# A change to a kernel

A Trainium2 kernel in raw Bass. Each change is traced through the code before it is run; then its result is given, and at the end why.

## The inputs

From the reference program:

~~~python
kernel_name = 'mk_decoder_postln_d1_seqx_r8_3b9038'
~~~

The reference program's inputs, by name, type and shape:

~~~text
x: float32 [4, 256, 256]
itok_BxS_13_99985: int32 [4, 256]
ctx_2048: float32 [4, 256, 256]
L0_attn_Wq: float32 [64, 256]
L0_attn_Wk: float32 [64, 256]
L0_attn_Wv: float32 [256, 256]
L0_attn_Wo: float32 [256, 256]
L0_ffn_Wr: float32 [256, 4]
L0_ffn_br: float32 [4]
L0_ffn_Wg: float32 [4, 256, 1024]
L0_ffn_Wu: float32 [4, 256, 1024]
L0_ffn_Wd: float32 [4, 1024, 256]
~~~

## The kernel

This version passes the check below. Parts that the changes do not touch are left out, as marked.

~~~python
from contextlib import ExitStack
import numpy as np
import concourse.bass as bass
from concourse import mybir
ALU = mybir.AluOpType
ACT = mybir.ActivationFunctionType
AX = mybir.AxisListType
F32 = mybir.dt.float32
F32R = mybir.dt.float32r
BF16 = mybir.dt.bfloat16
I32 = mybir.dt.int32
P = 128
D = 256
DK = D // P
BATCH, SEQ = 4, 256
TOKENS = BATCH * SEQ
CHUNKS = TOKENS // P
RANK = 64
E = 4
# ... lines 20 to 23 left out
FQ = F // NQ
T = (TOKENS + E * (P - 1)) // P
EPS = 1e-5
FAR = float(1 << 20)
TOK0 = 1024
TOK_SCALE = -2.0 ** 100
NO_TOKEN = 2.0 ** 126
LOW, HIGH = -3e38, 3e38
# ... lines 32 to 38 stand in the diff
CHUNK = GU + (FQ // P) * D
# ... lines 40 to 48 stand in the diff
ADDED_BY_PE = (T - 2, T - 1)
GROUP_OF = {t: n for n, (a, b) in enumerate(GROUPS) for t in range(a, b)}
GROUP_ENDING = {b - 1: n for n, (a, b) in enumerate(GROUPS)}
def route_kernel(nc, aw, xT_in, x_in, ids_in, wr_in, br_in, ctx_in, ctxn_in, wffn_in, out):
    scr1 = nc.dram_tensor("x1_sorted", (T * P, ROW), F32).ap()
    scr2 = nc.dram_tensor("x2_sorted", (BLOCKS2 * P, ROW), F32).ap()
    with ExitStack() as ctx:
        def sb(name, shape, dt=F32):
            return ctx.enter_context(nc.sbuf_tensor(name, shape, dt))
        def sem(name):
            return ctx.enter_context(nc.semaphore(name))
# ... lines 60 to 64 left out
        arena = sb("arena", [P, 7936])
        rows = sb("rows", [P, T, ROW])
        buf = sb("buf", [P, T, ROW])
# ... lines 68 to 70 left out
        ones_f = sb("ones_f", [P, P])
# ... lines 72 to 79 left out
        padrow = sb("padrow", [P, ROW])
        ident = sb("ident", [P, P])
        below = sb("below", [P, P], BF16)
        ones = sb("ones", [P, P], BF16)
        ids = sb("ids", [P, CHUNKS], I32)
        wr = sb("wr", [P, DK, E])
        br = sb("br", [1, E])
        one_row = sb("one_row", [1, P])
        tile_no = sb("tile_no", [P, T])
# ... lines 89 to 96 stand in the diff
        ge1 = sb("ge1", [P, E + 1, CHUNKS])
        m1 = sb("m1", [P, CHUNKS, E], BF16)
        m1cum = sb("m1cum", [P, CHUNKS + 1, E], BF16)
        pos1 = sb("pos1", [P, CHUNKS, E])
        key1 = sb("key1", [P, CHUNKS])
# ... lines 102 to 108 stand in the diff
        choice = sb("choice", [P, T, E + 2])
        run = sb("run", [P, T, E + 2])
        at_max = sb("at_max", [P, T, E + 2])
        tok_abs = sb("tok_abs", [P, T])
        whole = sb("whole", [P, BLOCKS])
        nth = sb("nth", [P, BLOCKS])
        flags = sb("flags", [P, 3, BLOCKS])
        count3 = sb("count3", [P, 3, BLOCKS])
# ... lines 117 to 124 stand in the diff
        row2 = sb("row2", [P, T], I32)
        outidx = sb("outidx", [P, T], I32)
# ... lines 127 to 129 left out
        stats = sb("stats", [P, 2, 6])
# ... lines 131 to 150 left out
        aT = carve(2 * 2 * SEQ).rearrange("p (b j i) -> p b j i", b=2, j=2)
        qk = carve(2 * 2 * SEQ).rearrange("p (b w i) -> p b w i", b=2, w=2)[0:RANK]
# ... lines 153 to 158 stand in the diff
        ctx_f = phase2[:, 0:CTX]
        ctx4 = ctx_f.rearrange("p (e k n) -> p e k n", e=E, k=DK)
# ... lines 161 to 165 left out
            return xr[:, o:o + D]
        bank = [ctx.enter_context(nc.psum_tensor(f"bank{i}", [P, 512], F32)) for i in range(8)]
# ... lines 168 to 184 stand in the diff
        wvo_done, wvo_copied = sem("wvo_done"), sem("wvo_copied")
        m1_ready, r1_done, route1 = sem("m1_ready"), sem("r1_done"), sem("route1")
        qk_done, z_done, s_done, t_done, o_done = (sem(n) for n in ("qk_done", "z_done", "s_done", "t_done", "o_done"))
        qk_copied, z_copied, exp_done, aT_copied = (sem(n) for n in ("qk_copied", "z_copied", "exp_done", "aT_copied"))
        negmax_ready, o_read = sem("negmax_ready"), sem("o_read")
        var_ready, rstd_ready, row_ready = sem("var_ready"), sem("rstd_ready"), sem("row_ready")
        split_hi, split_lo, split_lo_dve = sem("split_hi"), sem("split_lo"), sem("split_lo_dve")
        dve_step = sem("dve_step")
        x_done, xhi_done, xlo_done, g_done = (sem(n) for n in ("x_done", "xhi_done", "xlo_done", "g_done"))
        silu_done, h_done, ht_done, hhi_done, hlo_done = (
            sem(n) for n in ("silu_done", "h_done", "ht_done", "hhi_done", "hlo_done"))
        y_done, y_read = sem("y_done"), sem("y_read")
        d_ctxn = sem("d_ctxn")
        br_done, wrc_ready, m_done, router = (
            sem(n) for n in ("br_done", "wrc_ready", "m_done", "router"))
        mT_done, mT_copied = sem("mT_done"), sem("mT_copied")
        aggr_ready, x1_copied, h1_copied = sem("aggr_ready"), sem("x1_copied"), sem("h1_copied")
        ve2_ready, rstd2_ready = sem("ve2_ready"), sem("rstd2_ready")
        tok_ready, tok_moved = sem("tok_ready"), sem("tok_moved")
        y_evicted = sem("y_evicted")
        nmr2_ready = sem("nmr2_ready")
# ... lines 206 to 212 stand in the diff
        PIECES = CHUNK // PIECE
        LO_BY_DVE = [9, 10, 11, 4, 5, 6, 7, 8]
# ... lines 215 to 246 left out
        assert sum(ACT_SPLITS) == Q_PIECES
        share = [0, 1, 1, 2, 1, 2, 1, 2, 1, 1, 0]
        assert sum(share) == Q_PIECES and len(share) == T
# ... lines 250 to 256 stand in the diff
        def _(sp):
            xT_rows = xT_in.rearrange("p (k n) -> p k n", k=DK)
            def load_chunk(n):
                if n > BESIDE:
                    wait_los_of(sp, n - SLOTS if n > BESIDE + SLOTS else n - SLOTS - 1)
                sp.dma_start(stage[:, slot(n), :], wffn_in[n]).then_inc(d_chunk[slot(n)], 16)
            def load_beside():
                for i in range(PIECES):
                    sp.dma_start(beside[i], wffn_in[BESIDE][:, i * PIECE:(i + 1) * PIECE]).then_inc(d_beside, 16)
            sp.dma_start(awt[:, 0:QKW], aw[:, 0:QKW]).then_inc(d_aqk, 16)
            sp.dma_start(xT[:, :, 0:SEQ], xT_rows[:, :, 0:SEQ]).then_inc(d_xT0, 16)
            sp.dma_start(awt[:, QKW:], aw[:, QKW:]).then_inc(d_avo, 16)
            sp.dma_start(xT[:, :, SEQ:], xT_rows[:, :, SEQ:]).then_inc(d_xT, 16)
            load_chunk(0)
            sp.dma_start(buf[:, 0:CHUNKS, 0:D], x_in.rearrange("p (c d) -> p c d", c=CHUNKS)).then_inc(d_x, 16)
            sp.wait_ge(pad_ready, 1)
            sp.dma_start(scr1[WHOLE1 * P:T * P, :].rearrange("(p r) c -> p r c", p=P),
                         padrow[:].unsqueeze(1).broadcast_to([P, T - WHOLE1, ROW])).then_inc(d_init1, 16)
            load_chunk(1)
            sp.dma_start(ctxn, ctxn_in.rearrange("p (e k f) -> p e k f", e=E, k=DK)).then_inc(d_ctxn, 16)
# ... lines 277 to 285 stand in the diff
            for t in range(EARLY):
                sorted_rows(t)
# ... lines 288 to 295 stand in the diff
                return sp.value_load(row2[0:1, t:t + 1], min_val=0, max_val=(BLOCKS2 - 1) * P)
            def routed_row(t, r):
# ... lines 298 to 310 stand in the diff
            for n in range(E + SLOTS, NQ * E):
                load_chunk(n)
            sp.wait_ge(d_out, 16 * T)
        @block.gpsimd
        def _(pool):
            def const(ins):
                ins.then_inc(consts, 1)
                const.n += 1
# ... lines 319 to 331 left out
            const(g.iota(tile_no[:], pattern=[[1, T]], base=0, channel_multiplier=0,
                         allow_small_or_imprecise_dtypes=True))
            const(g.iota(tile_no1[:], pattern=[[1, T]], base=1, channel_multiplier=0,
                         allow_small_or_imprecise_dtypes=True))
            const(g.iota(begins[:], pattern=[[REGION, E], [P, CHUNKS]], base=0, channel_multiplier=0,
                         allow_small_or_imprecise_dtypes=True))
            const(g.iota(ends[:], pattern=[[REGION, E], [P, CHUNKS]], base=P, channel_multiplier=0,
# ... lines 339 to 352 stand in the diff
                                  pattern=[[1, P]], channel_multiplier=-1))
            const(g.iota(buf[:, 0:CHUNKS, TOK], pattern=[[P, CHUNKS]], base=TOK0, channel_multiplier=1,
                         allow_small_or_imprecise_dtypes=True))
            assert const.n == CONSTS
            pool.wait_ge(consts, CONSTS)
            g.memset(cap[:, :, 0:1], LOW).then_inc(tok_ready, 1)
            g.tensor_scalar(out=buf[:, 0:CHUNKS, TOK], in0=buf[:, 0:CHUNKS, TOK], scalar1=TOK_SCALE, scalar2=None,
                            op0=ALU.mult).then_inc(tok_ready, 1)
            def split(k):
                _, _, src, hi, lo = all_pieces[k]
                pool.wait_ge(split_hi, k + 1)
                g.tensor_tensor(out=lo, in0=src, in1=hi.bitcast(F32), op=ALU.subtract).then_inc(split_lo, 1)
# ... lines 365 to 368 left out
            def scatter1(c):
                pool.wait_ge(row_ready, c + 1)
                g.indirect_dma_start(out=scr1, out_offset=bass.IndirectOffsetOnAxis(ap=slot1[:, c:c + 1], axis=0),
                                     in_=buf[:, c, :], in_offset=None, bounds_check=T * P - 1,
                                     oob_is_err=False).then_inc(d_scat1[c // (2 * SORTED)], 16)
# ... lines 374 to 385 left out
            def move_tokens():
                for t in range(T):
                    pool.wait_ge(d_rows[t], 16)
                g.tensor_copy(choice[:, :, E + 1], rows[:, :, TOK]).then_inc(tok_moved, 1)
                g.tensor_copy(buf[:, :, TOK], rows[:, :, TOK]).then_inc(tok_moved, 1)
            def root2(n):
                a, b = GROUPS[n]
                pool.wait_ge(ve2_ready, n + 1)
                g.tensor_tensor(out=rstd2[:, a:b], in0=ve2[:, a:b], in1=mhalf[:, a:b],
                                op=ALU.pow).then_inc(rstd2_ready, 1)
            def scatter2(t):
                pool.wait_ge(slot_ready, GROUP_OF[t] + 1)
# ... lines 398 to 419 stand in the diff
                    if q < NQ - 1:
                        for k in quarter_pieces(q + 1, t):
                            split(k)
            root(LN3, 0, 0)
            for t in range(T):
# ... lines 425 to 427 left out
                g.indirect_dma_start(out=out, out_offset=bass.IndirectOffsetOnAxis(ap=outidx[:, t:t + 1], axis=0),
                                     in_=buf[:, t, 0:D], in_offset=None, bounds_check=TOKENS - 1,
                                     oob_is_err=False).then_inc(d_out, 16)
        @block.tensor
        def _(pe):
# ... lines 433 to 438 left out
            def idle_products(n):
                for _ in range(n):
                    mm(bank[2][:, :].rearrange("p (a b) -> p a b", a=4), ones[:], idle_rhs, start=True, stop=True)
# ... lines 442 to 585 left out
            def down(t):
                if t >= 2:
                    pe.wait_ge(y_read, t - 1)
# ... lines 589 to 593 left out
                for k in range(DK):
                    last = mm(pY[t % 2][:, 0:D + E], h1T[t % 2][:, k * P:(k + 1) * P],
                              ctx_f[:, bass.ds(off + (k * CW + E), D + E)],
                              start=k == 0 and t not in ADDED_BY_PE, stop=k == DK - 1)
                last.then_inc(y_done, 1)
            def rank(n):
                a, b = GROUPS[n]
# ... lines 601 to 611 stand in the diff
            pe.wait_ge(route1, 1)
            mm(pR[:, :, :], ones[:], base8[:], start=True, stop=False, skip_group_check=True)
            pe.wait_ge(o_read, CHUNKS)
            tx(0)
            for i in range(T + 2):
                if i + 1 < EARLY or EARLY < i + 1 < T:
                    tx(i + 1)
                if i < T:
                    up(i)
                if i + 1 == EARLY:
# ... lines 622 to 634 stand in the diff
                    pe.wait_ge(xlo_done, t - 1)
                for k in range(DK):
                    last = tr(fX[t % 2][:, k * P:(k + 1) * P], rows[:, t, k * P:(k + 1) * P], ident[:])
                last.then_inc(x_done, 1)
            def w_off(j):
                t = items[j][1]
                offs[j] = pe.value_load(off2[0:1, t:t + 1], min_val=0, max_val=(E - 1) * CHUNK)
                return offs[j]
            def fup(j):
                q, t = items[j]
                off = w_off(j)
                if t == 0:
                    if q == 0:
                        pe.wait_ge(split_lo_dve, len(LO_BY_DVE))
                    pe.wait_ge(split_lo, (q + 1) * Q_PIECES - len(LO_BY_DVE))
                if q == 0:
                    pe.wait_ge(xlo_done, t + 1)
                if j >= 2:
                    pe.wait_ge(h_done, T + j - 1)
                for k in range(DK):
                    w = bass.ds(off + ((q % 2) * E * CHUNK + k * 2 * FQ), 2 * FQ)
                    last = split_mm(fA[j % 2][:, :], x2s(t, 0)[:, k * P:(k + 1) * P], x2s(t, 1)[:, k * P:(k + 1) * P],
                                    w_hi[:, w], w_lo[:, w], k == 0, k == DK - 1)
                last.then_inc(g_done, 1)
            def fth(j):
                pe.wait_ge(h_done, T + j + 1)
                if j >= 2:
                    pe.wait_ge(hlo_done, j - 1)
                for k in range(FQ // P):
                    last = tr(fH[j % 2][:, k * P:(k + 1) * P], hid[:, (T + j) % 2, k * P:(k + 1) * P], ident[:])
                last.then_inc(ht_done, 1)
            def fdown(j):
                q, t = items[j]
                pe.wait_ge(hlo_done, j + 1)
                if j >= 2:
                    pe.wait_ge(y_read, T + j - 1)
                b = j % 2
                off = offs.pop(j)
                for k in range(FQ // P):
                    w = bass.ds(off + ((q % 2) * E * CHUNK + GU + k * D), D)
                    last = split_mm(fY[j % 2][:, 0:D], hT[:, b, 0, k * P:(k + 1) * P], hT[:, b, 1, k * P:(k + 1) * P],
                                    w_hi[:, w], w_lo[:, w], k == 0, k == FQ // P - 1)
# ... lines 677 to 703 stand in the diff
            act.dma_start(ids[:], ids_in).then_inc(d_ids, 16)
            act.dma_start(wr[:], wr_in.rearrange("p (k n) -> p k n", k=DK)).then_inc(d_wr, 16)
# ... lines 706 to 790 left out
            def h1copy(t):
                act.wait_ge(ht_done, t + 1)
                if t >= 2:
                    act.wait_ge(y_done, t - 1)
                a(h1T[t % 2], pH[:, 0:D], ACT.Copy).then_inc(h1_copied, 1)
            def norm2(t):
                act.wait_ge(nmr2_ready, GROUP_OF[t] + 1)
                a(buf[:, t, 0:D], buf[:, t, 0:D], ACT.Identity, bias=nmr2[:, t:t + 1],
                  scale=rstd2[:, t:t + 1]).then_inc(x2_ready, 1)
# ... lines 800 to 825 stand in the diff
            def fsilu(j):
                act.wait_ge(g_done, T + j + 1)
                act.wait_ge(h_done, T + j - 1)
                a(gate[:, (T + j) % 2, :], fA[j % 2][:, 0:FQ], ACT.Silu).then_inc(silu_done, 1)
            def fhhi(j):
                act.wait_ge(ht_done, T + j + 1)
                act.wait_ge(y_done, T + j - 1)
                a(hT[:, j % 2, 0, :], fH[j % 2][:, 0:FQ], ACT.Copy).then_inc(hhi_done, 1)
            def norm_row(t):
                act.wait_ge(nmr_ready, t + 1)
# ... lines 836 to 851 stand in the diff
                    if 1 <= i <= len(items):
                        fhhi(i - 1)
                t = i - 4 - (len(items) - T)
                if t >= 0:
                    norm_row(t)
                if i < len(items):
                    q, t = items[i]
# ... lines 859 to 865 left out
        def _(dve):
            v = nc.vector
            steps = [0]
            def step(ins):
                steps[0] += 1
                ins.then_inc(dve_step, 1)
                dve.wait_ge(dve_step, steps[0])
            def per_block(counts):
                return counts.unsqueeze(2).broadcast_to([P, E, CHUNKS])
            def by_expert(row):
                return row.rearrange("p (e c) -> p e c", e=E)
            def running(out, flags):
                step(v.tensor_tensor_scan(out=out, data0=ones32[:, 0:flags.shape[1]], data1=flags, initial=0.0,
                                          op0=ALU.mult, op1=ALU.add))
            def early_flags(counts):
                step(v.tensor_tensor(out=by_expert(whole[:]), in0=per_block(counts), in1=ends[:], op=ALU.is_ge))
                running(nth[:], whole[:])
# ... lines 883 to 907 left out
            def maxes(b):
                dve.wait_ge(s_done, b + 1)
                v.tensor_reduce(out=negmax[:, b % 2, :], in_=pS[b % 2][:, :].rearrange("p (i j) -> p i j", i=2),
                                axis=AX.X, op=ALU.max, negate=True).then_inc(negmax_ready, 1)
# ... lines 912 to 951 left out
            def row_moments(b, i):
                c = 2 * b + i
                row = buf[:, c, 0:D]
# ... lines 955 to 961 left out
            def row_norm(b, i):
                dve.wait_ge(rstd_ready, LN1 + 2 * b + i + 1)
                row = buf[:, 2 * b + i, 0:D]
                v.scalar_tensor_tensor(out=row, in0=row, scalar=mv[:, b % 2, i, 0:1],
                                       in1=rstd[:, b % 2, i:i + 1].broadcast_to([P, D]),
                                       op0=ALU.subtract, op1=ALU.mult).then_inc(row_ready, 1)
# ... lines 968 to 979 left out
            def hidden(t):
                dve.wait_ge(silu_done, t + 1)
                if t >= 2:
# ... lines 983 to 1004 stand in the diff
                if n == 0:
                    dve.wait_ge(tok_moved, 1)
                    dve.wait_ge(tok_ready, 2)
                dve.wait_ge(rstd2_ready, n + 1)
                v.scalar_tensor_tensor(out=nmr2[:, a:b], in0=mv2[:, a:b, 0], scalar=-1.0, in1=rstd2[:, a:b],
                                       op0=ALU.mult, op1=ALU.mult).then_inc(nmr2_ready, 1)
                for t in range(a, b):
                    v.scalar_tensor_tensor(out=choice[:, t, 1:E + 1], in0=buf[:, t, LOG:LOG + E], scalar=rstd2[:, t:t + 1],
                                           in1=br_all[:], op0=ALU.mult, op1=ALU.add).then_inc(logit_ready, 1)
                dve.wait_ge(logit_ready, b)
                step(v.tensor_tensor_scan(out=run[:, a:b, :].rearrange("p t e -> p (t e)"),
                                          data0=cap[:, 0:w, :].rearrange("p t e -> p (t e)"),
                                          data1=choice[:, a:b, :].rearrange("p t e -> p (t e)"),
                                          initial=LOW, op0=ALU.min, op1=ALU.max))
                step(v.tensor_tensor(out=at_max[:, a:b, :], in0=run[:, a:b, :],
                                     in1=run[:, a:b, E + 1:E + 2].broadcast_to([P, w, E + 2]), op=ALU.is_equal))
                v.tensor_tensor(out=m2[:, a:b, :], in0=at_max[:, a:b, 1:E + 2], in1=at_max[:, a:b, 0:E + 1],
                                op=ALU.subtract).then_inc(mask_ready, 1)
            def place(n):
                a, b = GROUPS[n]
                dve.wait_ge(mask_ready, n + 1)
                dve.wait_ge(r_done, n + 1)
# ... lines 1027 to 1057 stand in the diff
                                op=ALU.subtract).then_inc(xlo_done, 1)
            def low_part(k):
                _, _, src, hi, lo = all_pieces[k]
                dve.wait_ge(split_hi, k + 1)
                v.tensor_tensor(out=lo, in0=src, in1=hi.bitcast(F32), op=ALU.subtract).then_inc(split_lo_dve, 1)
# ... lines 1063 to 1091 stand in the diff
                v.tensor_tensor(out=hid[:, (T + j) % 2, :], in0=fA[j % 2][:, FQ:2 * FQ], in1=gate[:, (T + j) % 2, :],
                                op=ALU.mult).then_inc(h_done, 1)
            def fhlo(j):
                dve.wait_ge(hhi_done, j + 1)
                v.tensor_tensor(out=hT[:, j % 2, 1, :], in0=fH[j % 2][:, 0:FQ],
                                in1=hT[:, j % 2, 0, :].bitcast(F32), op=ALU.subtract).then_inc(hlo_done, 1)
            def fsum(j):
                q, t = items[j]
                dve.wait_ge(y_done, T + j + 1)
                if q == 0:
                    v.tensor_copy(acc[:, t, :], fY[j % 2][:, 0:D]).then_inc(y_read, 1)
                elif q < NQ - 1:
                    v.tensor_tensor(out=acc[:, t, :], in0=fY[j % 2][:, 0:D], in1=acc[:, t, :],
                                    op=ALU.add).then_inc(y_read, 1)
                if q == NQ - 2:
                    dve.wait_ge(y_read, T + j + 1)
                    step(v.scalar_tensor_tensor(out=acc[:, t, :], in0=acc[:, t, :], scalar=topw[:, t:t + 1],
                                                in1=rows[:, t, 0:D], op0=ALU.mult, op1=ALU.add))
# ... lines 1110 to 1125 left out
            def finish(t):
                dve.wait_ge(y_done, T + len(items) - T + t + 1)
                r = buf[:, t, 0:D]
                v.scalar_tensor_tensor(out=r, in0=fY[(len(items) - T + t) % 2][:, 0:D], scalar=topw[:, t:t + 1],
                                       in1=acc[:, t, :], op0=ALU.mult, op1=ALU.add).then_inc(y_read, 1)
                dve.wait_ge(y_read, len(items) + t + 1)
                step(v.bn_stats(stats[:, t % 2, :], r))
                step(v.bn_aggr(mv[:, t % 2, 0, :], stats[:, t % 2, :]))
                variance_eps(t % 2, 0).then_inc(var_ready, 1)
            def finish_norm(t):
                dve.wait_ge(rstd_ready, LN3 + t + 1)
                if t >= 2:
# ... lines 1138 to 1158 stand in the diff
                    gates()
                if i - 2 >= 3 * T and i - 2 < len(items):
# ... lines 1161 to 1199 left out
~~~

## The check

Each version is built for the chip and then run in the instruction-level simulator with its race detector on. The run must end, and the outputs must be finite and agree with the reference within bounds. A version can fail by a data race, a semaphore race, a deadlock, NaN or inf, wrong values, a read of memory that it has not written, or a refusal by the build. The simulator fills memory that was never written with NaN and refuses most reads of bytes that still belong to an earlier tile.

## Change 1, to the kernel above

~~~diff
--- before.py
+++ after.py
@@ -32,7 +32,7 @@
 LOG, TOK, RSTD, ROW = D, D + E, D + E + 1, 264
 XL = D + E
 QKW = DK * 2 * RANK
-REGION = TOKENS
+REGION = TOKENS + P
 BLOCKS2 = E * (REGION // P) + 1
 PIECE = 512
 GU = DK * 2 * FQ
@@ -40,9 +40,9 @@
 SLOTS = 3
 CW = E + D + E
 EARLY = 3
-LATE = T - EARLY
+MIDDLE = EARLY + 1
 SORTED = BATCH - 1
-ROUTED = 7
+ROUTED = (7, 9, 11)
 WHOLE1 = -(-(TOKENS - E * (P - 1)) // P)
 BLOCKS = E * CHUNKS
 GROUPS = [(0, 3), (3, 5), (5, 7), (7, 9), (9, 11)]
@@ -89,8 +89,10 @@
         begins = sb("begins", [P, E, CHUNKS])
         ends = sb("ends", [P, E, CHUNKS])
         expert_of = sb("expert_of", [P, BLOCKS])
-        expert_from = sb("expert_from", [P, E - 1])
         tile_no1 = sb("tile_no1", [P, T])
+        row_step = sb("row_step", [P, E, CHUNKS])
+        off_step = sb("off_step", [P, E, CHUNKS])
+        pad_from = sb("pad_from", [P, E], I32)
         ones32 = sb("ones32", [P, 3 * BLOCKS])
         mhalf = sb("mhalf", [P, T])
         idf = sb("idf", [P, CHUNKS])
@@ -102,7 +104,7 @@
         moved = sb("moved", [P, CHUNKS])
         slot1 = sb("slot1", [P, CHUNKS], I32)
         m2 = sb("m2", [P, T, E + 1], BF16)
-        base8 = sb("base8", [P, T + 2, E + 1], BF16)
+        base8 = sb("base8", [P, T + 3, E + 1], BF16)
         pos2 = sb("pos2", [P, T, E + 1])
         slot2 = sb("slot2", [P, T], I32)
         cap = sb("cap", [P, 3, E + 2])
@@ -117,8 +119,7 @@
         slot_of = sb("slot_of", [P, BLOCKS])
         shift = sb("shift", [P, BLOCKS + 1])
         step_of = sb("step_of", [P, BLOCKS])
-        block_no = sb("block_no", [P, T])
-        past = sb("past", [P, T, E - 1])
+        taken = sb("taken", [P, BLOCKS])
         expert = sb("expert", [P, T])
         off1 = sb("off1", [P, T], I32)
         off2 = sb("off2", [P, T], I32)
@@ -153,6 +154,7 @@
         mT = qk[0:E].rearrange("p b w i -> p b (w i)")
         acc = arena[:, 0:T * D].rearrange("p (t d) -> p t d", t=T)
         is_slot = arena[:, T * D:T * D + T * BLOCKS].rearrange("p (t j) -> p t j", t=T)
+        steps_to = arena[:, T * D + T * BLOCKS:T * D + 2 * T * BLOCKS].rearrange("p (t j) -> p t j", t=T)
         HALF = E * CHUNK
         CTXN, CTX = E * DK * D, E * DK * CW
         phase2 = w_hi[:, HALF + CTXN:HALF + CTXN + CTX + 4 * D].bitcast(F32)
@@ -168,17 +170,17 @@
         pQK, pZ, pS, pT, pR1, pW = bank[0], bank[1], bank[2:4], bank[4], bank[6], bank[7]
         pO = [bank[5], bank[7]]
         pX, pG, pH, pY = [bank[0], bank[7]], [bank[1], bank[5]], bank[2], [bank[3], bank[4]]
-        pR = bank[6][:, 0:(T + 2) * (E + 1)].rearrange("p (t e) -> p t e", e=E + 1)
+        pR = bank[6][:, 0:(T + 3) * (E + 1)].rearrange("p (t e) -> p t e", e=E + 1)
         pWrSum, pBr, pM = bank[5][:, 0:E], bank[5][:, 8:8 + E], pR1[:, 160:160 + E * DK * E]
         pMT = [bank[0][0:E, :], bank[1][0:E, :]]
         fX = [bank[0], bank[7]]
         fA, fH, fY = [bank[1], bank[5]], [bank[2], bank[6]], [bank[3], bank[4]]
         d_aqk, d_avo, d_xT0, d_xT, d_x, d_ids, d_wr = (
             sem(n) for n in ("d_aqk", "d_avo", "d_xT0", "d_xT", "d_x", "d_ids", "d_wr"))
-        d_init1, d_init2 = sem("d_init1"), sem("d_init2")
+        d_init1, d_pads = sem("d_init1"), sem("d_pads")
         d_chunk, d_beside = [sem(f"d_chunk{i}") for i in range(SLOTS)], sem("d_beside")
         d_rows = [sem(f"d_rows{t}") for t in range(T)]
-        d_scat1, d_scat2, d_out = [sem(f"d_scat1_{i}") for i in range(2)], [sem(f"d_scat2_{i}") for i in range(2)], sem("d_out")
+        d_scat1, d_scat2, d_out = [sem(f"d_scat1_{i}") for i in range(2)], [sem(f"d_scat2_{i}") for i in range(3)], sem("d_out")
         d_ctx = sem("d_ctx")
         consts = sem("consts")
         pad_ready = sem("pad_ready")
@@ -206,7 +208,7 @@
         x2_ready, nmr_ready = sem("x2_ready"), sem("nmr_ready")
         logit_ready, mask_ready, r_done, slot_ready = (
             sem(n) for n in ("logit_ready", "mask_ready", "r_done", "slot_ready"))
-        tables, row_table = sem("tables"), sem("row_table")
+        tables, row_table, pad_table = sem("tables"), sem("row_table"), sem("pad_table")
         lshift_ready, lexp_done = sem("lshift_ready"), sem("lexp_done")
         out_ready = sem("out_ready")
         LN1, LN3 = 0, CHUNKS
@@ -250,7 +252,7 @@
         def quarter_pieces(q, t):
             a = q * Q_PIECES + sum(share[:t])
             return range(a, a + share[t])
-        CONSTS = 23
+        CONSTS = 26
         items = [(q, t) for q in range(NQ) for t in range(T)]
         block = ctx.enter_context(nc.Block())
         @block.sync
@@ -277,9 +279,7 @@
             load_chunk(2)
             sp.dma_start(ctx4[:, :, :, E:E + D], ctx_in.rearrange("p (e k d) -> p e k d", e=E, k=DK)).then_inc(d_ctx, 16)
             load_beside()
-            pads2 = scr2.rearrange("(p r) c -> p r c", p=P)
-            HALF2 = BLOCKS2 // 2
-            sp.dma_start(pads2[:, 0:HALF2, :], padrow[:].unsqueeze(1).broadcast_to([P, HALF2, ROW])).then_inc(d_init2, 16)
+            sp.dma_start(scr2[(BLOCKS2 - 1) * P:BLOCKS2 * P, :], padrow[:]).then_inc(d_pads, 16)
             def sorted_rows(t):
                 sp.dma_start(rows[:, t, :], scr1[t * P:(t + 1) * P, :]).then_inc(d_rows[t], 16)
             sp.wait_ge(d_scat1[0], 16 * 2 * SORTED)
@@ -288,8 +288,6 @@
             sp.wait_ge(d_scat1[1], 16 * (CHUNKS - 2 * SORTED))
             for t in range(EARLY, T):
                 sorted_rows(t)
-            sp.dma_start(pads2[:, HALF2:BLOCKS2, :],
-                         padrow[:].unsqueeze(1).broadcast_to([P, BLOCKS2 - HALF2, ROW])).then_inc(d_init2, 16)
             for n in range(E, E + SLOTS):
                 load_chunk(n)
             def first_row(t):
@@ -298,13 +296,23 @@
                 sp.dma_start(rows[:, t, :], scr2[bass.ds(r, P), :]).then_inc(d_rows[t], 16)
             sp.wait_ge(row_table, 1)
             r = [first_row(t) for t in range(EARLY)]
-            sp.wait_ge(d_scat2[0], 16 * ROUTED)
+            sp.wait_ge(d_scat2[0], 16 * ROUTED[0])
             for t in range(EARLY):
                 routed_row(t, r[t])
+            sp.wait_ge(d_pads, 16)
+            sp.wait_ge(pad_table, 1)
+            r = [sp.value_load(pad_from[0:1, e:e + 1], min_val=e * REGION, max_val=e * REGION + TOKENS) for e in range(E)]
+            for e in range(E):
+                sp.dma_start(scr2[bass.ds(r[e], P), :], padrow[:]).then_inc(d_pads, 16)
             sp.wait_ge(row_table, 2)
-            r = {t: first_row(t) for t in range(EARLY, EARLY + 2)}
-            sp.wait_ge(d_scat2[1], 16 * (T - ROUTED))
-            for t in range(EARLY, T):
+            r = first_row(EARLY)
+            sp.wait_ge(d_scat2[1], 16 * (ROUTED[1] - ROUTED[0]))
+            routed_row(EARLY, r)
+            sp.wait_ge(row_table, 3)
+            r = {t: first_row(t) for t in range(MIDDLE, MIDDLE + 2)}
+            sp.wait_ge(d_pads, 16 * (1 + E))
+            sp.wait_ge(d_scat2[2], 16 * (ROUTED[2] - ROUTED[1]))
+            for t in range(MIDDLE, T):
                 if t not in r:
                     r[t] = first_row(t)
                 routed_row(t, r[t])
@@ -339,14 +347,16 @@
                          allow_small_or_imprecise_dtypes=True))
             const(g.iota(expert_of[:].rearrange("p (e c) -> p e c", e=E), pattern=[[1, E], [0, CHUNKS]], base=0,
                          channel_multiplier=0, allow_small_or_imprecise_dtypes=True))
-            const(g.iota(expert_from[:], pattern=[[CHUNKS, E - 1]], base=CHUNKS, channel_multiplier=0,
-                         allow_small_or_imprecise_dtypes=True))
             const(g.memset(cap[:], HIGH))
-            const(g.iota(base8[:, :, 0:E], pattern=[[0, T + 2], [REGION // P, E]], base=0, channel_multiplier=0,
+            const(g.iota(base8[:, :, 0:E], pattern=[[0, T + 3], [REGION // P, E]], base=0, channel_multiplier=0,
                          allow_small_or_imprecise_dtypes=True))
             const(g.memset(base8[:, :, E:E + 1], FAR / P))
+            const(g.memset(row_step[:], float(P)))
+            const(g.memset(off_step[:], 0.0))
             pool.wait_ge(consts, const.n)
             g.memset(padrow[:, TOK:TOK + 1], NO_TOKEN).then_inc(pad_ready, 1)
+            const(g.memset(row_step[:, :, CHUNKS - 1:CHUNKS], float(P + REGION - TOKENS)))
+            const(g.memset(off_step[:, 0:E - 1, CHUNKS - 1:CHUNKS], float(CHUNK)))
             const(g.affine_select(out=ident[:], in_=ident[:], compare_op=ALU.is_equal, fill=0.0, base=0,
                                   pattern=[[-1, P]], channel_multiplier=1))
             const(g.affine_select(out=below[:], in_=below[:], compare_op=ALU.is_gt, fill=0.0, base=0,
@@ -398,22 +408,20 @@
                 pool.wait_ge(x2_ready, t + 1)
                 g.indirect_dma_start(out=scr2, out_offset=bass.IndirectOffsetOnAxis(ap=slot2[:, t:t + 1], axis=0),
                                      in_=buf[:, t, :], in_offset=None, bounds_check=E * REGION - 1,
-                                     oob_is_err=False).then_inc(d_scat2[t // ROUTED], 16)
+                                     oob_is_err=False).then_inc(d_scat2[sum(t >= n for n in ROUTED)], 16)
             move_tokens()
             pool.wait_ge(tok_moved, 2)
             root2(0)
-            pool.wait_ge(d_init2, 32)
             scatter2(0)
             root2(1)
-            for t in range(1, 4):
+            scatter2(1)
+            scatter2(2)
+            root2(2)
+            for t in range(3, ROUTED[0]):
                 scatter2(t)
-            root2(2)
-            scatter2(4)
-            scatter2(5)
             root2(3)
-            scatter2(6)
             root2(4)
-            for t in range(ROUTED, T):
+            for t in range(ROUTED[0], T):
                 scatter2(t)
             for q in range(NQ):
                 for t in range(T):
@@ -601,11 +609,10 @@
                 pe.wait_ge(mask_ready, n + 1)
                 mm(pR[:, a:b, :], below[:], m2[:, a:b, :], start=False, stop=False, skip_group_check=True)
                 for s in range(a, b):
-                    end = T + 2 if s < ROUTED else T + 1
+                    end = T + 1 + sum(s < n for n in ROUTED[:2])
                     last = mm(pR[:, s + 1:end, :], ones[:], m2[:, s:s + 1, :].broadcast_to([P, end - s - 1, E + 1]),
                               start=False, stop=s == T - 1, skip_group_check=True)
                 last.then_inc(r_done, 1)
-            RANK_AT = {GROUPS[n][1] + 3: n for n in range(3)}
             idle_products(3)
             pe.wait_ge(d_ctx, 16)
             pe.wait_ge(router, 2)
@@ -622,13 +629,17 @@
                     tx(i + 1)
                 if 1 <= i <= T:
                     th(i - 1)
+                if i == 10:
+                    rank(2)
                 if 2 <= i:
                     down(i - 2)
-                if i in RANK_AT:
-                    rank(RANK_AT[i])
-            idle_products(6)
+                if i == 6:
+                    rank(0)
+                if i == 8:
+                    rank(1)
+            idle_products(13)
             rank(3)
-            idle_products(14)
+            idle_products(5)
             def ftx(t):
                 pe.wait_ge(d_rows[t], 32)
                 if t >= 2:
@@ -677,27 +688,35 @@
                 last.then_inc(y_done, 1)
             pe.wait_ge(tables, 2)
             ftx(0)
-            for i in range(len(items) + 2):
-                if i == EARLY:
+            rank(4)
+            ftx(1)
+            idle_products(3)
+            fup(0)
+            ftx(2)
+            fup(1)
+            fth(0)
+            fup(2)
+            fth(1)
+            fdown(0)
+            ftx(3)
+            fth(2)
+            fdown(1)
+            pe.wait_ge(tables, 3)
+            fup(3)
+            ftx(4)
+            fdown(2)
+            fth(3)
+            ftx(5)
+            pe.wait_ge(tables, 4)
+            fup(4)
+            for i in range(5, len(items) + 2):
+                if i + 1 < T:
+                    ftx(i + 1)
+                if i < len(items):
+                    fup(i)
+                if i <= len(items):
                     fth(i - 1)
-                    fdown(i - 2)
-                    pe.wait_ge(tables, 3)
-                    ftx(i)
-                    ftx(i + 1)
-                    fup(i)
-                else:
-                    if i + 1 < T and i + 1 != EARLY:
-                        ftx(i + 1)
-                    if i == 0:
-                        idle_products(3)
-                    if i < len(items):
-                        fup(i)
-                    if i == 0:
-                        rank(4)
-                    if 1 <= i <= len(items):
-                        fth(i - 1)
-                    if i >= 2:
-                        fdown(i - 2)
+                fdown(i - 2)
         @block.scalar
         def _(act):
             a = nc.scalar.activation
@@ -800,26 +819,24 @@
             def evict(t):
                 act.wait_ge(y_done, t + 1)
                 a(buf[:, t, 0:XL], pY[t % 2][:, 0:XL], ACT.Copy).then_inc(y_evicted, 1)
-            NORM_BEFORE_SILU = {6: 0, 7: 2, 8: 3, 10: 5}
-            NORM_BEHIND_COPY = {6: 1, 8: 4, 10: 6}
+            NORMS_AT = {6: (0, 1), 7: (2,), 8: (3,), 9: (4, 5), 10: (6,)}
             x1copy(0)
             for i in range(T + 1):
                 if i + 1 < EARLY or EARLY < i + 1 < T:
                     x1copy(i + 1)
-                if i in NORM_BEFORE_SILU:
-                    norm2(NORM_BEFORE_SILU[i])
                 if i < T:
                     silu(i)
                 if i + 1 == EARLY:
                     x1copy(i + 1)
                 if 1 <= i:
                     h1copy(i - 1)
-                if i in NORM_BEHIND_COPY:
-                    norm2(NORM_BEHIND_COPY[i])
+                for t in NORMS_AT.get(i, ()):
+                    norm2(t)
             evict(9)
             evict(10)
             norm2(7)
             norm2(8)
+            norm2(9)
             def fxhi(t):
                 act.wait_ge(x_done, T + t + 1)
                 a(x2s(t, 0), fX[t % 2][:, 0:D], ACT.Copy).then_inc(xhi_done, 1)
@@ -836,16 +853,19 @@
                 a(buf[:, t, 0:D], buf[:, t, 0:D], ACT.Identity, bias=nmr[:, t % 2:t % 2 + 1],
                   scale=rstd[:, t % 2, 0:1]).then_inc(out_ready, 1)
             fxhi(0)
-            norm2(9)
             norm2(10)
             for i in range(len(items) + 4):
-                if i == EARLY:
-                    fhhi(i - 1)
-                    fxhi(i)
-                    fxhi(i + 1)
-                    fsilu(i)
+                if i == 3:
+                    fxhi(3)
+                    fhhi(2)
+                    fsilu(3)
+                elif i == 4:
+                    fxhi(4)
+                    fhhi(3)
+                    fxhi(5)
+                    fsilu(4)
                 else:
-                    if i + 1 < T and i + 1 != EARLY:
+                    if i + 1 < T and i != 2:
                         fxhi(i + 1)
                     if i < len(items):
                         fsilu(i)
@@ -983,22 +1003,28 @@
                     dve.wait_ge(ht_done, t - 1)
                 v.tensor_tensor(out=hid[:, t % 2, :], in0=pG[t % 2][:, E:E + D], in1=gate[:, t % 2, :],
                                 op=ALU.mult).then_inc(h_done, 1)
-            def residual(t):
-                if t in ADDED_BY_PE:
-                    dve.wait_ge(y_evicted, t - ADDED_BY_PE[0] + 1)
-                    v.bn_stats(stats[:, t % 2, :], buf[:, t, 0:D]).then_inc(y_read, 1)
-                    dve.wait_ge(y_read, t + 1)
-                else:
-                    dve.wait_ge(y_done, t + 1)
-                    v.tensor_tensor(out=buf[:, t, 0:XL], in0=pY[t % 2][:, 0:XL], in1=rows[:, t, 0:XL],
-                                    op=ALU.add).then_inc(y_read, 1)
-                    dve.wait_ge(y_read, t + 1)
-                    step(v.bn_stats(stats[:, t % 2, :], buf[:, t, 0:D]))
+            def residual_sum(t):
+                dve.wait_ge(y_done, t + 1)
+                v.tensor_tensor(out=buf[:, t, 0:XL], in0=pY[t % 2][:, 0:XL], in1=rows[:, t, 0:XL],
+                                op=ALU.add).then_inc(y_read, 1)
+            def moments(t):
                 step(v.bn_aggr(mv2[:, t, :], stats[:, t % 2, :]))
                 if t in GROUP_ENDING:
                     s, e = GROUPS[GROUP_ENDING[t]]
                     v.scalar_tensor_tensor(out=ve2[:, s:e], in0=mv2[:, s:e, 1], scalar=EPS, in1=ones_f[:, 0:e - s],
                                            op0=ALU.add, op1=ALU.mult).then_inc(ve2_ready, 1)
+            def residual_moments(t):
+                dve.wait_ge(y_read, t + 1)
+                step(v.bn_stats(stats[:, t % 2, :], buf[:, t, 0:D]))
+                moments(t)
+            def residual(t):
+                residual_sum(t)
+                residual_moments(t)
+            def evicted_moments(t):
+                dve.wait_ge(y_evicted, t - ADDED_BY_PE[0] + 1)
+                v.bn_stats(stats[:, t % 2, :], buf[:, t, 0:D]).then_inc(y_read, 1)
+                dve.wait_ge(y_read, t + 1)
+                moments(t)
             def choose(n):
                 a, b = GROUPS[n]
                 w = b - a
@@ -1027,31 +1053,54 @@
                 step(v.tensor_tensor(out=pos2[:, a:b, :], in0=pR[:, a:b, :], in1=m2[:, a:b, :], op=ALU.mult))
                 with nc.allow_low_precision(reason="row numbers below 2^21, exact in the sum's fp32"):
                     v.tensor_reduce(out=slot2[:, a:b], in_=pos2[:, a:b, :], axis=AX.X, op=ALU.add).then_inc(slot_ready, 1)
-            def row_tables(a, b):
+            def is_slot_of(a, b):
                 w = b - a
                 step(v.tensor_tensor(out=is_slot[:, a:b, :], in0=nth[:].unsqueeze(1).broadcast_to([P, w, BLOCKS]),
                                      in1=tile_no[:, 0:w].unsqueeze(2).broadcast_to([P, w, BLOCKS]), op=ALU.is_le))
-                step(v.tensor_reduce(out=block_no[:, a:b], in_=is_slot[:, a:b, :], axis=AX.X, op=ALU.add))
-                v.scalar_tensor_tensor(out=row2[:, a:b], in0=block_no[:, a:b], scalar=float(P), in1=ones_f[:, 0:w],
-                                       op0=ALU.mult, op1=ALU.mult).then_inc(row_table, 1)
+            def summed_steps(a, b, steps):
+                w = b - a
+                step(v.tensor_tensor(out=steps_to[:, a:b, :], in0=is_slot[:, a:b, :],
+                                     in1=steps[:].rearrange("p e c -> p (e c)").unsqueeze(1).broadcast_to([P, w, BLOCKS]),
+                                     op=ALU.mult))
+            def row_tables(a, b):
+                summed_steps(a, b, row_step)
+                with nc.allow_low_precision(reason="row numbers below 2^13, exact in the sum's fp32"):
+                    v.tensor_reduce(out=row2[:, a:b], in_=steps_to[:, a:b, :], axis=AX.X,
+                                    op=ALU.add).then_inc(row_table, 1)
             def offset_tables(a, b):
-                w = b - a
-                step(v.tensor_tensor(out=past[:, a:b, :], in0=block_no[:, a:b].unsqueeze(2).broadcast_to([P, w, E - 1]),
-                                     in1=expert_from[:].unsqueeze(1).broadcast_to([P, w, E - 1]), op=ALU.is_ge))
-                step(v.tensor_reduce(out=expert[:, a:b], in_=past[:, a:b, :], axis=AX.X, op=ALU.add))
-                v.scalar_tensor_tensor(out=off2[:, a:b], in0=expert[:, a:b], scalar=float(CHUNK), in1=ones_f[:, 0:w],
-                                       op0=ALU.mult, op1=ALU.mult).then_inc(tables, 1)
+                dve.wait_ge(row_table, {0: 1, EARLY: 2, MIDDLE: 3}[a])
+                summed_steps(a, b, off_step)
+                with nc.allow_low_precision(reason="offsets below 2^13, exact in the sum's fp32"):
+                    v.tensor_reduce(out=off2[:, a:b], in_=steps_to[:, a:b, :], axis=AX.X,
+                                    op=ALU.add).then_inc(tables, 1)
             def early_tables():
-                dve.wait_ge(r_done, GROUP_OF[ROUTED - 1] + 1)
-                early_flags(pR[:, T + 1, 0:E])
+                dve.wait_ge(r_done, GROUP_OF[ROUTED[0] - 1] + 1)
+                early_flags(pR[:, T + 2, 0:E])
+                is_slot_of(0, EARLY)
                 row_tables(0, EARLY)
                 early_chosen()
-            def late_tables():
-                step(v.tensor_tensor(out=by_expert(whole[:]), in0=per_block(pR[:, T, 0:E]), in1=begins[:], op=ALU.is_gt))
+            def middle_flags():
+                dve.wait_ge(r_done, GROUP_OF[ROUTED[1] - 1] + 1)
+                step(v.tensor_tensor(out=by_expert(whole[:]), in0=per_block(pR[:, T + 1, 0:E]), in1=ends[:], op=ALU.is_ge))
                 step(v.tensor_tensor(out=whole[:], in0=whole[:], in1=flags[:, 0, :], op=ALU.subtract))
                 running(nth[:], whole[:])
-                row_tables(EARLY, T)
-                offset_tables(EARLY, T)
+            def middle_table():
+                is_slot_of(EARLY, MIDDLE)
+                row_tables(EARLY, MIDDLE)
+            def middle_chosen():
+                step(v.scalar_tensor_tensor(out=taken[:], in0=nth[:], scalar=1.0, in1=whole[:],
+                                            op0=ALU.is_le, op1=ALU.mult))
+                step(v.tensor_tensor(out=taken[:], in0=taken[:], in1=flags[:, 0, :], op=ALU.add))
+            def pad_rows():
+                dve.wait_ge(r_done, len(GROUPS))
+                v.tensor_copy(pad_from[:], pR[:, T, 0:E]).then_inc(pad_table, 1)
+            def late_flags():
+                step(v.tensor_tensor(out=by_expert(whole[:]), in0=per_block(pR[:, T, 0:E]), in1=begins[:], op=ALU.is_gt))
+                step(v.tensor_tensor(out=whole[:], in0=whole[:], in1=taken[:], op=ALU.subtract))
+                running(nth[:], whole[:])
+            def late_table():
+                is_slot_of(MIDDLE, T)
+                row_tables(MIDDLE, T)
             def fxlo(t):
                 dve.wait_ge(xhi_done, t + 1)
                 v.tensor_tensor(out=x2s(t, 1), in0=fX[t % 2][:, 0:D], in1=x2s(t, 0).bitcast(F32),
@@ -1063,29 +1112,42 @@
             los = iter(LO_BY_DVE)
             for _ in range(LOS_BEFORE):
                 low_part(next(los))
-            CHOOSE_AT = {GROUPS[n][1] + 2: n for n in range(3)}
-            PLACE_AT = {GROUPS[n][1] + 3: n for n in range(3)}
-            for i in range(T):
+            for i in range(T - 1):
                 hidden(i)
                 for _ in range(LOS_BEHIND[i] if i < len(LOS_BEHIND) else 0):
                     low_part(next(los))
-                if i in CHOOSE_AT:
-                    choose(CHOOSE_AT[i])
-                if i in PLACE_AT:
-                    place(PLACE_AT[i])
-                if i >= 2:
+                if i == 6:
+                    place(0)
+                if i == 9:
+                    choose(2)
+                    residual_sum(7)
+                elif i >= 2:
                     residual(i - 2)
+                if i == 5:
+                    choose(0)
+                if i == 7:
+                    choose(1)
+                if i == 8:
+                    place(1)
+            place(2)
+            hidden(10)
+            residual_moments(7)
             early_tables()
-            residual(9)
+            residual(8)
+            evicted_moments(9)
+            evicted_moments(10)
             choose(3)
-            residual(10)
+            offset_tables(0, EARLY)
             place(3)
-            offset_tables(0, EARLY)
             choose(4)
+            middle_flags()
             fxlo(0)
+            pad_rows()
+            middle_table()
             place(4)
             fxlo(1)
-            late_tables()
+            middle_chosen()
+            late_flags()
             def fhidden(j):
                 dve.wait_ge(silu_done, T + j + 1)
                 dve.wait_ge(ht_done, T + j - 1)
@@ -1138,21 +1200,32 @@
                     dve.wait_ge(out_ready, t - 1)
                 v.scalar_tensor_tensor(out=nmr[:, t % 2:t % 2 + 1], in0=mv[:, t % 2, 0, 0:1], scalar=-1.0,
                                        in1=rstd[:, t % 2, 0:1], op0=ALU.mult, op1=ALU.mult).then_inc(nmr_ready, 1)
-            for i in range(len(items) + 3):
-                if i == EARLY:
-                    fhlo(i - 1)
-                    fxlo(i)
-                    fxlo(i + 1)
-                    fhidden(i)
+            fhidden(0)
+            late_table()
+            for i in range(1, len(items) + 3):
+                if i == 3:
+                    fxlo(3)
+                    fhlo(2)
+                    fsum(1)
+                    fhidden(3)
+                elif i == 4:
+                    fxlo(4)
+                    fsum(2)
+                    fhlo(3)
+                    fxlo(5)
+                    fhidden(4)
                 else:
-                    if 1 <= i and i + 1 < T and i + 1 != EARLY:
+                    if i + 1 < T and i != 2:
                         fxlo(i + 1)
                     if i < len(items):
                         fhidden(i)
-                    if 1 <= i <= len(items):
+                    if i <= len(items):
                         fhlo(i - 1)
-                if 2 <= i <= len(items) + 1 - T:
-                    fsum(i - 2)
+                    if 2 <= i <= len(items) + 1 - T:
+                        fsum(i - 2)
+                if i == 2:
+                    offset_tables(EARLY, MIDDLE)
+                    offset_tables(MIDDLE, T)
                 if i == T - 1:
                     shifted_logits()
                 if i == T + 1:
~~~

### Trace

1. Hunks in order.
   - Constants: REGION 1024 to 1152, BLOCKS2 33 to 37, MIDDLE=4, ROUTED=(7,9,11).
   - SBUF: `row_step`, `off_step`, `pad_from`, `taken` in; `expert_from`, `block_no`, `past` out; `base8` T+3 deep; `steps_to` in the arena.
   - PSUM: `pR` is 14*5=70 columns of bank 6.
   - Semaphores: `d_init2` becomes `d_pads`; third `d_scat2`; `pad_table`; CONSTS 26.
   - SP: one dummy-block pad, four dynamic pads, a middle routed row.
   - Pool: constants, scatter order, no `d_init2` wait.
   - PE: rank ends and places, unrolled start of the FFN loop.
   - ACT: norm2 order, special trips 3 and 4.
   - DVE: split residuals, summed-step tables, middle and late flags, reordered head and loop.

2. Constants. `expert_from` goes (-1), two memsets come before `pool.wait_ge(consts, const.n)` and two after: 23-1+4=26. The last-column memsets follow the wait that covers the full ones. Growth in SBUF is a few hundred bytes.

3. Does the summed table give the right row? `nth <= tile_no` marks every block before the target. For block c of expert e the sum is 128*(8e+c)+128e = 1152e+128c. With no target all 32 count: 4096+512=4608=(37-1)*128, the dummy block. Offsets add CHUNK at the ends of experts 0 to 2, so e*CHUNK, and the dummy gets 3*CHUNK. base8 holds 9e, times 128 partitions = 1152e, small enough for exact bf16. This closes.

4. Pads. `pR[:, T, e]` is 1152e+count. The pad covers 128 rows from there, at most 1152e+1152, inside the region. Scattered rows lie below the count, so addresses are disjoint. Late partial blocks read up to 127 rows past the count, which the pad wrote, behind `sp.wait_ge(d_pads, 16 * (1 + E))` = 80. The wait at 16 precedes the four further issues, so no other increment can meet it. Slot 3 reads a whole block or the dummy, after that same wait. Early slots are not behind `d_pads`; they would touch the dummy only with fewer than three whole blocks after seven tiles.

5. Rank ends. s<7: end T+3; s=7,8: T+2; s=9,10: T+1. So column T holds all, T+1 nine tiles, T+2 seven tiles. Correct for `early_flags(pR[:, T + 2, 0:E])` and `pR[:, T + 1, 0:E]`.

6. Deadlock in the first phase? choose(0) sits at DVE i=5, rank(0) at PE i=6 after down(4), which needs y_read 3, already given. DVE place(0) waits r_done 1 after hidden(6), whose up(6) precedes rank(0). choose(2) at i=9 needs root2(2), behind scatter2(2), behind norm2(2) at ACT i=7. ACT at i=9 waits in norm2(5) for nmr2_ready 3, given by choose(2), which needs silu(9), issued earlier. rank(2) comes before down(8), place(2) follows the DVE loop; th(9) needs hidden(9), done. down(10) needs y_read 9 from residual(8), after `early_tables`, which needs only r_done 3. No cycle.

7. Deadlock around rank(4)? PE waits tables 2, from offset_tables(0, EARLY), before choose(4). ftx(0) waits d_rows[0] at 32, which needs seven scatters and row_table 1. rank(4) then waits mask_ready 5 from choose(4). `pad_rows` waits r_done 5 after fxlo(0), which needs only ftx(0) and fxhi(0). No cycle.

8. Unrolled FFN. fup(0), fup(1), fth(0), fup(2), fth(1), fdown(0) match DVE fhidden(0), late table, fxlo(2), fhidden(1), fhlo(0). ftx(3) waits xlo_done 2. fdown(2) waits hlo_done 3, from DVE trip 3's fhlo(2), whose fhhi(2) follows fth(2). fsum(1) needs fdown(1), ahead of the tables wait. Trip 4: ftx(4), fdown(2), fth(3), ftx(5) feed fxlo(4), fsum(2), fhlo(3), fxlo(5). `tables` 3 and 4 come at the end of DVE trip 2, before PE needs them. This closes.

9. `steps_to` reuse: `row_table` waits precede the offset overwrites; the arena range ends at 2816+352+352=3520 of 7936. What else is carved there is left out. Remaining readers of `expert` are left out too.

10. Bank 6 between PE and DVE: is each DVE read ordered against the next rank? place(0) at i=6 precedes choose(1) at i=7; place(1) at i=8 precedes choose(2) at i=9; place(2) and `early_tables` precede choose(3); place(3) precedes choose(4). Each first read of pR is inside a `step`, so it completes before the following `mask_ready` can rise. These close.

11. The new read breaks the chain. DVE order is:
   `place(3)`, `choose(4)`, `middle_flags()`, `fxlo(0)`.
   middle_flags waits `r_done` at GROUP_OF[8]+1=4, then runs `in0=per_block(pR[:, T + 1, 0:E])`. choose(4) has already posted mask_ready 5. On PE, `rank(4)` waits `pe.wait_ge(mask_ready, n + 1)` = 5 and writes `pR[:, 9:11]` and `pR[:, s + 1:12]`. Its earlier waits are tables 2 and d_rows[0] at 32; none follows middle_flags. The DVE wait of 4 does not cover rank(4), which raises r_done to 5.

12. Does address separation save it? rank(4) stops at column T (11) and the read is of column 12, so values are intact. But both are bank 6, all 128 partitions. The Trainium skill's PSUM page says TensorE writing and VectorE reading the same bank and quadrant at once raise PSUM_COLLISION even at disjoint columns, and that guarding must be by bank × quadrant. The same mask_ready increment releases PE just as DVE moves to this read, so overlap is plausible in time as well as unordered.

13. Later reads: `pad_rows` waits r_done 5, place(4) as well, late_flags follow; all behind rank(4), the last writer before fth(1) uses bank 6. fth(1) needs h_done from fhidden(1), issued after late_flags' steps. Ordered.

14. Weighing: tables, pads, counts and queues hold on the printed lines. The one fault met is the unordered pair in bank 6: middle_flags' read against rank(4)'s matmuls. It is missing order on every schedule, though a detector working only on bytes would see disjoint columns. The forecast is a race report of the bank-conflict kind.

Verdict before the run: it fails with a data race (chance of passing: 33 in 100).

### Result

The version failed with a data race.

~~~text
PsumBankConflict: PSUM bank conflict (core 0): PE WRITE(bank6) and the earlier DVE READ(bank6) both use PSUM bank 6, partitions 0-31, and nothing orders them: the earlier instruction is DVE instruction #195 and engine PE is only synchronized with DVE instructions through #194.
Prior Instruction I-5067 : DVE TensorTensor wait:S[r_done]>=4 out=[dt.float32@whole_set:[[32, 128], [1, 32]]] in=[dt.float32@bank6_set+60:[[512, 128], [1, 4], [0, 8]], dt.float32@ends_set:[[32, 128], [1, 32]]] op=AluOpType.is_ge  update:S[dve_step]++1
Current Instruction I-1371 :  PE Matmult wait:S[mask_ready]>=5 out=[dt.float32@bank6_set+45:[[512, 128], [1, 10]]] in=[dt.bfloat16@m2_set+45:[[55, 128], [1, 10]], dt.bfloat16@below_set:[[128, 128], [1, 128]]] start_tensor_calc=False stop_tensor_calc=False tile_size=(128, 128) tile_position=(0, 0) 
~~~

## Trying a fix

Step 11 found it: DVE #195 reads bank6+60, column 12, behind r_done 4; `rank(4)` writes +45, column 9, behind mask_ready 5 and knows DVE only through #194. The read must finish before `choose(4)` releases PE; moving `middle_flags()` ahead supplies that without a semaphore.

~~~diff
--- before.py
+++ after.py
@@ -1140,6 +1140,6 @@
             offset_tables(0, EARLY)
             place(3)
+            middle_flags()
             choose(4)
-            middle_flags()
             fxlo(0)
             pad_rows()
~~~

`place(3)` already waits for r_done 4, so the move adds no dependency and no cycle. The stepped read of column 12 now completes before mask_ready 5 can rise, and `choose(4)` touches neither `whole` nor `nth`. The later reads of `pR` wait for r_done 5. The remaining risk is a second fault that the first hid, in the pads or the unrolled loop; the printed waits there appear to close. Chance of passing: 80 in 100.

The patched version passed the check.

The run confirms that `middle_flags()` ahead of `choose(4)` satisfies the check; the patched version was not run on a chip. The patch cures the fault and keeps the whole change. The try's words "adds no dependency" hold only for what DVE waits for: the move does make `rank(4)` depend on the read, and that is the cure. Nor is it the only order that would do, since a read behind a wait for r_done 5 would be ordered after `rank(4)`. It gives up a little: the subtraction and the scan in `middle_flags()` touch no PSUM, yet `rank(4)` now waits for them too.

## Why change 1 failed

The rule is from the Trainium skill's PSUM page: two engines must be ordered per bank and quadrant, not per address. Before change 1 there was no middle read: `early_tables()` read before `choose(3)`, and `late_tables()` came behind `place(4)`, which waits for the last rank.

By that page a chip does not arbitrate: an overlap in time raises `PSUM_COLLISION`, and the reader mostly gets wrong data. Harm is possible whenever the two overlap; not run.

The trace in hindsight. The forecast was right. Steps 11 and 12 decided it. The message confirms both the pair and bank-level checking, which settles the doubt in step 14 about a detector working only on bytes. Step 4's remark that early slots are not behind `d_pads` is neither shown nor refuted by the result; the repair leaves those lines alone. Step 9 rested partly on left-out arena and `expert` lines.

To carry over. When a change adds a VectorE or ScalarE access to a PSUM bank that TensorE still writes, check its order against every matmul into the same bank and quadrant, even when their columns are disjoint. Either the access completes before the semaphore increment that releases the matmul, or it waits for the matmul's completion.
